# A change to a kernel

A Trainium2 kernel in raw Bass. Each change is traced through the code before it is run; then its result is given, and at the end why.

## The inputs

The reference program's inputs, by name, type and shape:

~~~text
x: float32 [3125, 64]
src: int32 [53125]
dst: int32 [53125]
edge_attr_64: float32 [53125, 64]
edge_weight: float32 [53125]
node_vec1: float32 [3125, 1]
node_vec1_n2: float32 [3125, 1]
L1_gnn_qTrans: float32 [64, 64]
L1_gnn_kTrans: float32 [64, 64]
L1_gnn_vTrans: float32 [64, 64]
L2_gnn_W_self: float32 [64, 64]
L2_gnn_b_self: float32 [64]
L2_gnn_W_neigh: float32 [64, 64]
L2_gnn_b_neigh: float32 [64]
L3_gnn_ps_w: float32 [1, 64]
~~~

## The kernel

This version passes the check below. Parts that the changes do not touch are left out, as marked.

~~~python
import concourse.bass as bass
from concourse import mybir
from contextlib import ExitStack
F32, F16, BF16, I32 = mybir.dt.float32, mybir.dt.float16, mybir.dt.bfloat16, mybir.dt.int32
SIZE = {F32: 4, I32: 4, F16: 2, BF16: 2}
ALU, ACT, AX = mybir.AluOpType, mybir.ActivationFunctionType, mybir.AxisListType
N, E, D = 3125, 53125, 64
P = 125
T = N // P
J = E // P
HEADS, HD = 4, D // 4
M1 = D + HEADS
TB = 7
NBANK = -(-T // TB)
K0, ALPHA, EPS = 10, 0.1, 1e-5
CJ = 25
ROUND = 12582912.0
L = 128
C = T + 1
Q = T * C
QT = -(-Q // L)
GSCALE = 4096.0
HSCALE = 2048.0
PSCALE = 4096.0
CH = 4
NCH = -(-T // CH)
JT = J // T
JP = JT + 1
BT = 5
W2 = 2 * C
JH = 9
TA = 14
AG = [4] * 6 + [2]
KG = [14, 12]
SU = 5
OW = L
CP = C // 2
CH2 = CP * L
TOP_W, TOP_CJ, TOP_N, NTOP = 3, 4, 5, 6
HALF = (T + 1) // 2
SPLIT = [(0, 120), (120, P)]
def graph_net(nc, x, src, dst, edge_attr, edge_weight, cj, ci,
              wq, wk, wv, w_self, b_self, w_neigh, b_neigh, ps_w, out):
    ctx = ExitStack()
    with ctx:
        def sb(name, shape, dt=F32):
            return ctx.enter_context(nc.sbuf_tensor(name, shape, dt))
        def sem(name):
            return ctx.enter_context(nc.semaphore(name))
        g_table = nc.dram_tensor("g_table", [N, D], F32).ap()
        kv_table = nc.dram_tensor("kv_table", [N, 2 * D], F32).ap()
        slot_rows = nc.dram_tensor("slot_rows", [3, Q * L], BF16).ap()
        w_table = nc.dram_tensor("w_table", [L * Q, 2], F32).ap()
        ohd_table = nc.dram_tensor("ohd_table", [T, L, CP * OW * 2], BF16).ap()
        ohs_table = nc.dram_tensor("ohs_table", [T, L, CP * OW * 2], BF16).ap()
        oht_table = nc.dram_tensor("oht_table", [T, L, 2 * CH2], BF16).ap()
        edge_place = nc.dram_tensor("edge_place", [E, 3], F32).ap()
# ... lines 58 to 62 left out
        turn_row = h_room[:, 0:CH2].bitcast(BF16).rearrange("p (u x) -> p u x", u=2)
# ... lines 64 to 70 left out
        sls_h = sb("sls_h", [L, Q], F16)
# ... lines 72 to 103 left out
            def __init__(self, at=0):
                self.at = at
# ... lines 106 to 130 left out
        def adj_oh_words(g, e, n):
            at = (2 * g + e) * KG[0] * OW // 2
            return hl_room[:, at:at + n * OW // 2].bitcast(BF16)
# ... lines 134 to 138 left out
        ohs_half = [w.rearrange("p (a r b) -> p a r b", a=n // 2, b=2) for w, n in zip(ohs_words, KG)]
# ... lines 140 to 220 left out
        parts2 = cv([P, T, 2, D], F16)
        def pairs(lanes, n):
            return lanes.rearrange("p (a b) -> p a b", b=2).unsqueeze(2).to_broadcast([L, n // 2, OW, 2])
        def nodes(n):
            return rep2[:, :, :].unsqueeze(1).to_broadcast([L, n // 2, OW, 2])
        ps = ctx.enter_context(nc.psum_tensor("ps", [L, 8, 512], F32))
        acc = ps[:, 2:2 + NBANK, :]
        EA_BLOCKS = -(-CJ * D // L)
        EA_GROUPS = [(c, a, min(4, EA_BLOCKS - a)) for c in range(J // CJ) for a in range(0, EA_BLOCKS, 4)]
        EA_RUN, EA_FLAG, EA_STD, EA_SORT = 8, 40, 44, 48
        EA_BETWEEN = (48, 50, 52, 54, 57, 59, 62, 64)
        EARLY = EA_FLAG // 4
        ea_v = edge_attr.rearrange("(p j) f -> p (j f)", p=P)
        class Sems(dict):
            def __missing__(self, name):
                self[name] = sem(name)
                return self[name]
        S = Sems()
        block = ctx.enter_context(nc.Block())
        PASSES = ["deg"] + ["l0"] * K0 + ["l1", "l2", "l3"]
        WIDTH = {"deg": 1, "l0": D, "l1": M1, "l2": D, "l3": D}
        GROUPS = {"l1": [2] * (C // 2), "l2": [6, 6, 6, 8], "l3": [6, 6, 6, 8]}
        BY_VEC, BY_ACT = 3, 1
        RING = 6
        BANKS = [0, 1, 6, 7]
        TURN = [(t, min(4, T - t)) for t in range(0, T, 4)]
        WAYS = "vavavav"
        PLAN = []
# ... lines 249 to 254 left out
        def turn(g):
            return sum(p[1] == PLAN[g][1] for p in PLAN[:g + 1])
        def made_by(g):
            return sum(p[0][2:] == "_x" for p in PLAN[:g + 1])
        def fill(layer, emit_h, emit_x):
            for g, (name, owner, first, n) in enumerate(PLAN):
                if name[:2] != layer:
                    continue
                if g >= len(BANKS):
                    nc.tensor.wait_ge(S["taken_" + PLAN[g - len(BANKS)][1]], turn(g - len(BANKS)))
                if name == layer + "_x":
                    h = PLAN.index(next(p for p in PLAN if p[0] == layer + "_h" and p[2] <= first < p[2] + p[3]))
                    nc.tensor.wait_ge(S["taken_" + PLAN[h][1]], turn(h))
                for k in range(n):
                    last = (emit_x if name == layer + "_x" else emit_h)(first + k, k, BANKS[g % len(BANKS)])
                last.then_inc(S["bank_full"], 1)
        def take(eng, me, layer, copy_h, use_x):
            for g, (name, owner, first, n) in enumerate(PLAN):
                if name == layer + "_h" and owner == me:
                    eng.wait_ge(S["bank_full"], g + 1)
                    copy_h(first, n, BANKS[g % len(BANKS)]).then_inc(S["taken_" + me], 1)
                if name == layer + "_x" and use_x is not None:
                    eng.wait_ge(S["bank_full"], g + 1)
                    if me == "v":
                        use_x(first, n, BANKS[g % len(BANKS)], made_by(g)).then_inc(S["taken_v"], 1)
                    else:
                        use_x(first, n, BANKS[g % len(BANKS)]).then_inc(S["high_made"], 1)
        def path(eng):
            eng.wait_ge(S["flag_ready"], 1)
            return eng.value_load(flag[0:1, 0:1], min_val=0, max_val=1)
        def one_hots_kept(eng):
            for u in range(2):
                for half in range(2):
                    eng.wait_ge(S[f"ohd_out{u}{half}"], 16 * ((T + 1 - u) // 2))
        LAST = 4
        KEPT = [0, 1, 2, 4]
        def kept_part(k):
            return sum(k >= a for a in KEPT) - 1
        ROOMS = 2
        SPREAD = 2
        def bank_of(m, q):
            return m + 4 if m < SPREAD and q % 2 else m
        def arrived(p, name, q, t, of=4):
            had = len(range(q, T, of)) if p == "l3" else 0
            return S[f"{name}{q}"], 16 * had + (t * 4 + (16 - 4 * (t % 4 if type(t) is int else q)))
        def tile_steps(eng, body, start=LAST, by=2):
            last = LAST
            for s in range(start):
                body(s, s % by, [k for k in range(last + 1) if k <= s])
            while (T - start) % by:
                body(start, start % by, range(last + 1))
                start += 1
            with eng.Fori(0, (T - start) // by) as i:
                for u in range(by):
                    body(i * by + (start + u), (start + u) % by, range(last + 1))
            for s in range(T, T + last):
                body(s, s % by, [k for k in range(last + 1) if s - k < T])
        def quad_steps(eng, body, start):
            last = LAST
            for s in range(start):
                body(s, s % 4, [k for k in range(last + 1) if k <= s], (s - 4) // 2)
            with eng.Fori(0, (T - start) // 4) as i:
                for u in range(4):
                    body(i * 4 + (start + u), (start + u) % 4, range(last + 1), i * 2 + (start + u - 4) // 2)
            for s in range(T, T + last):
                body(s, s % 4, [k for k in range(last + 1) if s - k < T], (s - 4) // 2)
        @block.sync
        def _(sp):
# ... lines 323 to 325 left out
            sp.wait_ge(S["psw2_clear"], 1)
            with nc.allow_non_contiguous_dma("two columns of the edge projection"):
                for e in range(2):
                    sp.dma_start(psw2[e * D:(e + 1) * D, CJ - 1 + e:CJ + e], ps_w.rearrange("o f -> f o")).then_inc(S["psw2_in"], 16)
# ... lines 330 to 341 left out
            sp.dma_start(w_table.rearrange("(r q) c -> r (q c)", r=L), blank).then_inc(S["w_cleared"], 16)
            with nc.allow_non_contiguous_dma("node vectors of one column"):
                sp.dma_start(cjs[:, :], cj.rearrange("(t p) o -> p (t o)", p=P)).then_inc(S["par_in"], 16)
                sp.dma_start(cis[:, :], ci.rearrange("(t p) o -> p (t o)", p=P)).then_inc(S["par_in"], 16)
            way = path(sp)
            def load_rows():
                sp.sem_inc(S["l1_ohT"], ROOMS)
                sp.sem_inc(S["l1_first"], ROOMS)
                def row(room, tab, d):
                    return sp.dma_start(room, slot_rows[tab, bass.ds(d * (C * L), C * L)].partition_broadcast(L))
                def body(d, par, on):
                    if 0 in on:
                        for e, tab in enumerate((1, 2)):
                            sp.wait_ge(S["l1_first" if e == 0 else "l1_ohT"], d + 1)
                            row(rows_l1[e][:, par], tab, d).then_inc(S[f"l1_row{e}{par}"], 16)
                    if 4 in on:
                        sp.wait_ge(S["l1_scat"], d - 3)
                        sp.dma_start(ohd_words[:, par], ohs_table[bass.ds(d - 4, 1)].rearrange("t p x -> p (t x)")
                                     ).then_inc(S[f"l1_ohd{par}"], 16)
                tile_steps(sp, body)
                sp.wait_ge(S["l1_ohT"], T + ROOMS)
            def load_one_hots(p):
                ng = len(GROUPS[p])
                def turned(d, q):
                    sp.dma_start(oht[q], oht_table[bass.ds(d, 1)].rearrange("t p x -> p (t x)")).then_inc(S[f"oht_in{q}"], 16)
                def odd(d, q):
                    sp.dma_start(odd_words[q // 2], ohd_table[bass.ds(d, 1)].rearrange("t p x -> p (t x)")).then_inc(S[f"odd_in{q}"], 16)
                def kept(k):
                    sp.dma_start(kept_ohd[:, k], ohd_table[2 * k]).then_inc(S[f"kept{kept_part(k)}"], 16)
                def body(d, q, on):
                    if 0 in on and not (type(d) is int and d < 4):
                        sp.wait_ge(S[p + "_gath"], (d - 1) * ng)
                        turned(d, q)
                    if 3 in on and q % 2 == 0 and not (type(d) is int and d < 8):
                        sp.wait_ge(S[p + "_scat"], d - 4)
                        odd(d - 3, (q + 1) % 4)
# ... lines 378 to 389 left out
                odd(3, 3)
                tile_steps(sp, body, 9, 4)
            def store_out():
                sp.wait_ge(S["out_ready"], 1)
                for a, b in SPLIT:
                    sp.dma_start(out.rearrange("(t p) f -> p t f", p=P)[a:b], xs[a:b, :, :]).then_inc(S["out_in"], 16)
                sp.wait_ge(S["out_in"], 32)
            with sp.If(way < 1):
                for a, b in SPLIT:
                    sp.dma_start(edge_place.rearrange("(p j) c -> p (j c)", p=P)[a:b], place[a:b].rearrange("p j c -> p (j c)")
                                 ).then_inc(S["place_out"], 16)
                sp.wait_ge(S["place_out"], 32)
                for a, b in ((0, 80), (80, BT * JT)):
                    sp.dma_start(placed[a:b], edge_place.rearrange("(b r p) c -> r b (p c)", r=BT * JT, p=P)[a:b]).then_inc(S["place_back"], 16)
                sp.wait_ge(S["rowT_ready"], 6)
                for e in range(3):
                    full = Q // L
                    sp.dma_start(slot_rows[e, 0:full * L * L].rearrange("(c q r) -> q c r", q=L, r=L),
                                 rowT[:, e, 0:full, :]).then_inc(S["rows_out"], 16)
                    sp.dma_start(slot_rows[e, full * L * L:Q * L].rearrange("(q r) -> q r", r=L),
                                 rowT[0:Q - full * L, e, full, :]).then_inc(S["rows_out"], 16)
                def keep_one_hots(d, u, at):
                    for half in range(2):
                        a = sum(KG[:half]) * OW
                        sp.wait_ge(S["adj_oh"], at + (2 * half + 2))
                        sp.dma_start(ohd_table[bass.ds(d, 1), :, a:a + KG[half] * OW].rearrange("t p x -> p (t x)"), dst_words[u][half]
                                     ).then_inc(S[f"ohd_out{u}{half}"], 16)
                with sp.Fori(0, T // 2) as i:
                    for u in range(2):
                        keep_one_hots(i * 2 + u, u, i * 8 + u * 4)
                keep_one_hots(T - 1, 0, (T - 1) * 4)
                sp.wait_ge(S["rows_out"], 96)
                sp.wait_ge(S["base_ready"], 1)
                sp.wait_ge(S["hl_ready"], NCH)
                def turn_half(t, half):
                    sp.wait_ge(S[f"turn_out{half}"], t * 16 + 16)
                    sp.dma_start(turn_row[:, half], slot_rows[0, bass.ds(t * (C * L) + half * CH2, CH2)].partition_broadcast(L)).then_inc(S[f"turn_in{half}"], 16)
                def keep_half(t, half):
                    a = sum(KG[:half]) * OW
                    sp.wait_ge(S["ohs_made"], t * 2 + (half + 1))
                    sp.dma_start(ohs_table[bass.ds(t, 1), :, a:a + KG[half] * OW].rearrange("t p x -> p (t x)"), ohs_words[half]
                                 ).then_inc(S[f"ohs_out{half}"], 16)
                    sp.wait_ge(S["turn_made"], t * 2 + (half + 1))
                    sp.dma_start(oht_table[bass.ds(t, 1), :, half * CH2:(half + 1) * CH2].rearrange("t p x -> p (t x)"), turn_row[:, half]
                                 ).then_inc(S[f"turn_out{half}"], 16)
                turn_half(0, 0)
                with sp.Fori(0, T - 1) as t:
                    turn_half(t, 1)
                    keep_half(t, 0)
                    turn_half(t + 1, 0)
                    keep_half(t, 1)
                turn_half(T - 1, 1)
                keep_half(T - 1, 0)
                keep_half(T - 1, 1)
                for half in range(2):
                    sp.wait_ge(S[f"turn_out{half}"], 16 * (T + 1))
                for half in range(2):
                    sp.wait_ge(S[f"ohs_out{half}"], 16 * (T + 1))
                for a, b in SPLIT:
                    sp.dma_start(xs[a:b, :, :], x.rearrange("(t p) f -> p t f", p=P)[a:b]).then_inc(S["x_back"], 16)
                sp.wait_ge(S["rows_out"], 96)
                sp.wait_ge(S["l0_done"], 1)
                load_rows()
                one_hots_kept(sp)
                sp.wait_ge(S["l1_agg"], 1)
                load_one_hots("l2")
                sp.wait_ge(S["l2_scat"], T + 2)
                load_one_hots("l3")
                store_out()
            with sp.Else():
                sp.dma_start(g_src, src.rearrange("(p j) -> p j", p=P)).then_inc(S["g_in"], 16)
                sp.dma_start(g_dst, dst.rearrange("(p j) -> p j", p=P)).then_inc(S["g_in"], 16)
                sp.dma_start(g_w, edge_weight.rearrange("(p j) -> p j", p=P)).then_inc(S["g_in"], 16)
                for c in range(J // CJ):
                    if c >= 2:
                        sp.wait_ge(S["g_ea_used"], c - 1)
                    sp.dma_start(ea[:, c % 2], ea_v[:, c * CJ * D:(c + 1) * CJ * D]).then_inc(S[f"g_ea_in{c % 2}"], 16)
                for n in range(K0):
                    sp.wait_ge(S["table_ready"], n + 1)
                    sp.dma_start(g_table.rearrange("(t p) f -> p t f", p=P), h[:, :, :]).then_inc(S["table_in"], 16)
                sp.wait_ge(S["table_ready"], K0 + 1)
                sp.dma_start(kv_table.rearrange("(t p) f -> p t f", p=P), kvs[:, :, D:]).then_inc(S["table_in"], 16)
                sp.dma_start(g_table.rearrange("(t p) f -> p t f", p=P), kvs[:, :, 0:D]).then_inc(S["table_in"], 16)
                sp.wait_ge(S["table_ready"], K0 + 2)
                sp.dma_start(g_table.rearrange("(t p) f -> p t f", p=P), h[:, :, :]).then_inc(S["table_in"], 16)
                sp.wait_ge(S["table_ready"], K0 + 3)
                sp.dma_start(g_table.rearrange("(t p) f -> p t f", p=P), h[:, :, :]).then_inc(S["table_in"], 16)
                store_out()
        @block.gpsimd
        def _(pool):
# ... lines 480 to 504 left out
            def gathers(n, p):
                k = 2 if p == "l1" else 1
                pool.wait_ge(S["table_in"], 16 * (n if p == "l0" else n + 1))
                with pool.Fori(0, J) as j:
                    pool.wait_ge(S["idx_ready"], n * J + 1 + j)
                    pool.sem_inc(S["gather_turn"], 1)
                    if p == "l1":
                        pool.indirect_dma_start(rows, None, kv_table, bass.IndirectOffsetOnAxis(idx_s, 0)).then_inc(S[f"gathered{n // 2}"], 16)
                        pool.indirect_dma_start(rows_q, None, g_table, bass.IndirectOffsetOnAxis(idx_d, 0)).then_inc(S[f"gathered{n // 2}"], 16)
                    else:
                        pool.indirect_dma_start(rows[:, 0:D], None, g_table, bass.IndirectOffsetOnAxis(idx_s, 0)).then_inc(S[f"gathered{n // 2}"], 16)
            with pool.If(way < 1):
                pool.wait_ge(S["pa_ready"], 1)
                pool.wait_ge(S["w_cleared"], 16)
                pool.wait_ge(S["wpa_ready"], 1)
                assert EARLY * CJ % SU == 0
                for g in range(J // SU):
                    if g * SU == EARLY * CJ:
# ... lines 523 to 531 left out
                pool.dma_start(wsl, w_table.rearrange("(r q) c -> r q c", r=L)).then_inc(S["wsl_in"], 16)
            with pool.Else():
                pool.wait_ge(S["g_free"], 1)
                pool.iota(node_i, pattern=[[1, N]], base=0, channel_multiplier=0).then_inc(S["g_pool"], 1)
                pool.memset(zeros, 0.0).then_inc(S["g_pool"], 1)
                for n in range(K0):
                    gathers(n + 1, "l0")
                gathers(K0 + 1, "l1")
                gathers(K0 + 2, "l2")
                gathers(K0 + 3, "l3")
        @block.scalar
        def _(act):
            def squares(n):
                for k, (a, b) in enumerate(((0, HALF), (HALF, T))):
                    act.wait_ge(S["centred"], 2 * n + k + 1)
                    act.activation(base[:, a:b, :], h[:, a:b, :], ACT.Square).then_inc(S["squared"], 1)
            def std_of_var(n):
                act.wait_ge(S["var_ready"], n)
                act.activation(std[:, :], var[:, :], ACT.Sqrt).then_inc(S["std_ready"], 1)
            def edge_layer(p):
                groups = GROUPS[p]
                ng = len(groups)
                m1 = 2 * M1 if p == "l1" else 2 * D
                if p == "l1":
# ... lines 556 to 561 left out
                    def rows(a, b):
                        for m in range(a, b):
                            act.wait_ge(S["l1_gath"], (s - 1) * ng + (2 * ng + m + 1))
                            if m == 0:
                                act.wait_ge(S["l1_val"], s)
                            act.activation(G1[:, 1 - par, 2 * m:2 * m + 2, :],
                                           ps[:, m % RING, 0:2 * 3 * D].rearrange("p (c f) -> p c f", c=2),
                                           ACT.Copy).then_inc(S["l1_rows"], 1)
# ... lines 570 to 603 left out
            def load_features(c):
                for a, b in SPLIT:
                    act.dma_start(ea_in[a:b, c % 2], ea_v[a:b, c * CJ * D:(c + 1) * CJ * D]).then_inc(S[f"ea_in{c % 2}"], 16)
            def turned_logits(c):
                act.wait_ge(S["ea_dot"], 4 * (c + 1))
                act.activation(zT[:, c], ps[0:CJ + 1, 7, 0:P], ACT.Copy).then_inc(S["z_turned"], 1)
            def turned_features(a, b):
                for g in range(a, b):
                    c, first, n = EA_GROUPS[g]
                    act.wait_ge(S["ea_T"], g + 1)
                    if g >= 2:
                        act.wait_ge(S["ea_dot"], g - 1)
                    act.activation(eaT[:, g % 2, 0:n * P], ps[:, 5 + g % 2, 0:n * P], ACT.Copy).then_inc(S["ea_turned"], 1)
                    if first + n == EA_BLOCKS and c + 2 < J // CJ:
                        load_features(c + 2)
                    if first == 0 and c and c != EARLY:
                        turned_logits(c - 1)
# ... lines 621 to 628 left out
            def turned_h(layer, to, x):
                take(act, "a", layer, lambda t, n, b: act.activation(
                    to[0:D, t:t + n, :], ps[0:D, b, 0:n * P].rearrange("p (t n) -> p t n", t=n), ACT.Copy), x)
            def chunks(i):
                for u in range(2):
                    for c in range(NCH):
                        n = u * NCH + c
                        act.wait_ge(S["mains"], i * (2 * NCH) + (n + 1))
                        act.wait_ge(S["combined"], i * (2 * NCH) + (n + 1))
                        w = min(CH, T - CH * c) * P
                        act.activation(part[:, n % 2, 0, 0:w], ps[:, c, 0:w], ACT.Copy, scale=1 / PSCALE).then_inc(S["part_high"], 1)
            with act.If(way < 1):
# ... lines 641 to 656 left out
                with act.Fori(0, T) as d:
# ... lines 658 to 662 left out
                    act.activation(adj[:, T - 1, bass.ds(d * P, P)], ps[0:P, 6, 0:P], ACT.Copy)
                    act.activation(spill[:, bass.ds(d, 1), :].rearrange("p s d -> p (s d)"), ps[0:P, 6, P:2 * P], ACT.Copy).then_inc(S["adj_taken"], 1)
                std_of_var(2)
                act.wait_ge(S["g_ready"], 1)
# ... lines 667 to 709 left out
        def _(vec):
            steps = [0]
            def step(ins):
                steps[0] += 1
                ins.then_inc(S["vec_step"], 1)
                vec.wait_ge(S["vec_step"], steps[0])
            class Chain:
                def __init__(self, name):
                    self.name, self.n = name, 0
                def __call__(self, ins, at=None):
                    self.n += 1
                    ins.then_inc(S[self.name], 1)
                    vec.wait_ge(S[self.name], self.n if at is None else at + self.n)
            def per_node(v):
                return v[:, :].unsqueeze(2).to_broadcast([P, T, D])
            n_norms = [0]
            def std_from_act():
                n_norms[0] += 1
                vec.wait_ge(S["std_ready"], n_norms[0])
            def first_norm():
                step(vec.tensor_reduce(mean[:, :], xs[:, :, :], AX.X, ALU.add))
                step(vec.tensor_scalar(mean[:, :], mean[:, :], 1.0 / D, None, ALU.mult))
                step(vec.tensor_tensor(h[:, :, :], xs[:, :, :], per_node(mean), ALU.subtract))
                step(vec.tensor_tensor(base[:, :, :], h[:, :, :], h[:, :, :], ALU.mult))
                step(vec.tensor_reduce(var[:, :], base[:, :, :], AX.X, ALU.add))
                vec.tensor_scalar(var[:, :], var[:, :], 1.0 / D, EPS, ALU.mult, ALU.add).then_inc(S["var_ready"], 1)
                std_from_act()
                step(vec.reciprocal(rstd[:, :], std[:, :]))
                step(vec.scalar_tensor_tensor(h[:, :, :], h[:, :, :], 0.0, per_node(rstd), ALU.max, ALU.mult))
# ... lines 739 to 759 left out
            def gather_aggregate(p):
# ... lines 761 to 763 left out
                with vec.Fori(0, J) as j:
                    vec.wait_ge(S["scattered"], b + j + 1)
                    here, there, here_f = (g_src, g_dst, g_srcf) if p == "l1" else (g_dst, g_src, g_dstf)
                    vec.tensor_copy(idx_d, here[:, bass.ds(j, 1)])
                    vec.tensor_copy(idx_s, there[:, bass.ds(j, 1)]).then_inc(S["idx_ready"], 1)
                    vec.tensor_scalar(hit, node_f, here_f[:, bass.ds(j, 1)], None, ALU.is_equal).then_inc(S["hit_ready"], 1)
                    if p == "deg":
                        vec.memset(msg[:, 0:1], 1.0).then_inc(S["msg_ready"], 1)
                    else:
                        vec.wait_ge(S[f"gathered{n // 2}"], (16 * J if n % 2 and n > 1 else 0) + k + j * k)
                    if p == "l0":
                        vec.tensor_copy(msg[:, 0:D], rows[:, 0:D]).then_inc(S["msg_ready"], 1)
                    if p == "l2":
                        vec.tensor_scalar(msg[:, 0:D], rows[:, 0:D], g_w[:, bass.ds(j, 1)], None, ALU.mult).then_inc(S["msg_ready"], 1)
                    if p == "l3":
                        vec.tensor_scalar(msg[:, 0:D], rows[:, 0:D], g_pa[:, bass.ds(j, 1)], None, ALU.mult).then_inc(S["msg_ready"], 1)
                    if p == "l1":
                        vec.tensor_tensor(qk, rows[:, 0:D], rows_q, ALU.mult).then_inc(S["qk_step"], 1)
# ... lines 782 to 796 left out
            def turned_h(layer, to, x):
                take(vec, "v", layer, lambda t, n, b: vec.tensor_copy(
                    to[0:D, t:t + n, :], ps[0:D, b, 0:n * P].rearrange("p (t n) -> p t n", t=n)), x)
            def low_qkv(t, n, b, made):
                vec.wait_ge(S["high_made"], made)
                return vec.tensor_tensor(parts[:, t:t + n, 1, :], ps[0:P, b, 0:n * 3 * D].rearrange("p (t n) -> p t n", t=n),
                                         parts[:, t:t + n, 0, :], ALU.subtract)
            def self_and_low(t, n, b, made):
                both = ps[0:P, b, 0:n * 2 * D].rearrange("p (t n) -> p t n", t=n)
                vec.wait_ge(S["high_made"], made)
                vec.tensor_tensor(xs[:, t:t + n, :], xs[:, t:t + n, :], both[:, :, 0:D], ALU.add)
                return vec.tensor_tensor(parts2[:, t:t + n, 1, :], both[:, :, D:], parts2[:, t:t + n, 0, :], ALU.subtract)
            def copied_qkv(t, n, b, made):
                return vec.tensor_copy(kvs[:, t:t + n, :], ps[0:P, b, 0:n * 3 * D].rearrange("p (t n) -> p t n", t=n))
            def self_and_neighbours(t, n, b, made):
                both = ps[0:P, b, 0:n * 2 * D].rearrange("p (t n) -> p t n", t=n)
                vec.tensor_tensor(xs[:, t:t + n, :], xs[:, t:t + n, :], both[:, :, 0:D], ALU.add)
                return vec.tensor_copy(h[:, t:t + n, :], both[:, :, D:])
# ... lines 815 to 821 left out
                def ohT_of(s, par, e):
                    if e == 0:
                        vec.wait_ge(S["l1_gath"], s * ng + ng)
                    vec.wait_ge(S[f"l1_row{e}{par}"], s * 8 + (16 - 8 * par))
                    vec.tensor_scalar(ohT[:, par, e], rows_l1[e][0:P, par], lane[0:P, :], None, ALU.is_equal
                                      ).then_inc(S["l1_ohT" if e else "l1_first"], 1)
# ... lines 828 to 954 left out
            def degree_norm():
                vec.tensor_copy(var[:, :], deg[:, :]).then_inc(S["var_ready"], 1)
                std_from_act()
                vec.reciprocal(rdeg[:, :], deg[:, :])
                step(vec.reciprocal(norm[:, :], std[:, :]))
            def attention_sum():
                step(vec.tensor_tensor(h[:, :, :].rearrange("p t (a d) -> p t a d", a=HEADS),
                                       agg[:, 0:T, 0:D].rearrange("p t (a d) -> p t a d", a=HEADS),
                                       agg[:, 0:T, D:M1].unsqueeze(3).to_broadcast([P, T, HEADS, HD]), ALU.mult))
                step(vec.tensor_tensor(xs[:, :, :], xs[:, :, :], h[:, :, :], ALU.add))
            def add_sums():
                step(vec.tensor_tensor(h[:, :, :], agg[:, 0:T, 0:D], per_node(coef), ALU.mult))
                step(vec.tensor_tensor(xs[:, :, :], xs[:, :, :], h[:, :, :], ALU.add))
            before = steps[0], n_norms[0]
            with vec.If(way < 1):
# ... lines 970 to 1011 left out
                def column(c):
                    return ps[0:P, c, 0:J].rearrange("p (t k) -> p t k", k=JT)
# ... lines 1014 to 1018 left out
                def sort_tile(t, par):
                    def over(tab, n):
                        return tab[:, bass.ds(t, 1), :].rearrange("p t (a b) -> p (t a) b", b=2).unsqueeze(2).to_broadcast([P, JP // 2, n, 2])
                    def numbers(n):
                        return rep2[0:P, 0:n, :].unsqueeze(1).to_broadcast([P, JP // 2, n, 2])
                    vec.wait_ge(S["to_slot"], t + 1)
                    vec.tensor_tensor(hit_col, numbers(W2), over(col_c, W2), ALU.is_equal).then_inc(S["hit_col"], 1)
                    vec.wait_ge(S["sorted"], t + 1)
                    vec.tensor_tensor(to_lane[par], numbers(L), over(lane_c, L), ALU.is_equal).then_inc(S["to_lane"], 1)
                    vec.wait_ge(S["hit_col"], t + 1)
                    vec.tensor_tensor(to_col[par], hit_col, over(load_c, W2), ALU.mult).then_inc(S["to_slot"], 1)
                vec.sem_inc(S["to_slot"], 1)
                with vec.Fori(0, T // 2) as i:
                    for u in range(2):
                        sort_tile(i * 2 + u, u)
# ... lines 1034 to 1043 left out
                fast(vec.tensor_scalar(sl, sl, -1.0, None, ALU.add))
                fast(vec.tensor_scalar(bits, sl, -1.0, None, ALU.is_equal))
                fast(vec.tensor_tensor(dl, dl, bits, ALU.subtract))
                vec.tensor_copy(sl_h[:, :], sl)
                vec.tensor_copy(dl_h[:, :], dl)
                for tab, tab_s in ((sl, sl_s), (dl, dl_s)):
                    by_tile = tab[:, :].rearrange("p (d c) -> p c d", c=C)
                    vec.tensor_copy(tab_s[:, :, 0:T], by_tile[:, 0:T, :])
                    fast(vec.tensor_copy(tab_s[:, :, T], by_tile[:, T, :]))
                fast(vec.tensor_copy(sls_h[:, :].rearrange("p (s c) -> p s c", c=C), sl_s))
                vec.sem_inc(S["slots_ready"], 1)
                def one_hots(d, half, u, out=None):
                    c, n = sum(KG[:half]), KG[half]
                    vec.tensor_tensor(src_oh[half], nodes(n), pairs(sl_h[:, bass.ds(d * C + c, n)], n), ALU.is_equal).then_inc(S["adj_oh"], 1)
                    if out is not None:
                        vec.wait_ge(S[f"ohd_out{u}{half}"], out)
                    vec.tensor_tensor(dst_oh[u][half], nodes(n), pairs(dl_h[:, bass.ds(d * C + c, n)], n), ALU.is_equal).then_inc(S["adj_oh"], 1)
                vec.wait_ge(S["pa_ready"], 2)
                one_hots(0, 0, 0)
                one_hots(0, 1, 0)
                def next_tile(i, u, out):
                    vec.wait_ge(S["adj_used"], i + 1)
                    one_hots(i + 1, 0, 1 - u, out)
                    vec.wait_ge(S["adj_mm"], i * 7 + 14)
                    one_hots(i + 1, 1, 1 - u, out)
                next_tile(0, 0, None)
                next_tile(1, 1, 16)
                with vec.Fori(0, (T - 3) // 2) as i:
                    for u in range(2):
                        next_tile(i * 2 + (u + 2), u, i * 16 + (16 + 16 * u))
# ... lines 1074 to 1079 left out
                fast(vec.tensor_scalar(coef[:, :], norm[:, :], GSCALE, None, ALU.mult))
                fast(vec.tensor_tensor(h[:, :, :], h[:, :, :], per_node(coef), ALU.mult))
                vec.sem_inc(S["g_ready"], 1)
                one_hots_kept(vec)
                fast(vec.tensor_copy(hl[0:P, 0, :, 0:D], h[:, :, :]))
                fast(vec.tensor_tensor(hl[0:P, 0, :, D:], h[:, :, :], hl[0:P, 0, :, 0:D], ALU.subtract))
                fast(vec.tensor_scalar(coef[:, :], rdeg[:, :], (1 - ALPHA) * PSCALE, None, ALU.mult))
                vec.wait_ge(S["rows_out"], 96)
                fast(vec.memset(part[:, :, :, CH * P:], 0.0))
                vec.sem_inc(S["mains_taken"], NCH)
                vec.sem_inc(S["hl_ready"], NCH)
                vec.sem_inc(S["sums_read"], 1)
                vec.wait_ge(S["base_ready"], 1)
                def low_sums(i, n):
                    c = n % NCH
                    w = min(CH, T - CH * c) * P
                    vec.wait_ge(S["part_high"], i * (2 * NCH) + (n + 1))
                    vec.scalar_tensor_tensor(part[:, n % 2, 1, 0:w], ps[:, c, 0:w], 1 / PSCALE, part[:, n % 2, 0, 0:w],
                                             ALU.mult, ALU.subtract).then_inc(S["mains_taken"], 1)
                def new_nodes(i, n, last):
                    u, c = n // NCH, n % NCH
                    k = min(CH, T - CH * c)
                    t = slice(CH * c, CH * c + k)
                    turned = ps[0:P, 7, 0:k * D].rearrange("p (t f) -> p t f", t=k)
                    to = h[:, t, :] if last else h_new[:, 0:k, :]
                    if last and c == 0:
                        for half in range(2):
                            vec.wait_ge(S[f"turn_out{half}"], 16 * (T + 1))
                    vec.wait_ge(S["combined"], i * (2 * NCH) + (n + 3))
                    vec.wait_ge(S["hl_ready"], i * (2 * NCH) + (n + NCH))
                    vec.tensor_tensor(to, turned, coef[:, t].unsqueeze(2).to_broadcast([P, k, D]), ALU.mult
                                      ).then_inc(S["sums_read"], 1)
                    vec.wait_ge(S["sums_read"], i * (2 * NCH) + (n + 2))
                    vec.tensor_tensor(to, to, base[:, t, :], ALU.add).then_inc(S["g_step"], 1)
                    vec.wait_ge(S["g_step"], i * (4 * NCH) + (2 * n + 1))
                    vec.tensor_copy(hl[0:P, 1 - u, t, 0:D], to).then_inc(S["g_step"], 1)
                    vec.wait_ge(S["g_step"], i * (4 * NCH) + (2 * n + 2))
                    vec.tensor_tensor(hl[0:P, 1 - u, t, D:], to, hl[0:P, 1 - u, t, 0:D], ALU.subtract
                                      ).then_inc(S["hl_ready"], 1)
                def scatter_one_hots(t, k):
                    j, half = k // 2, k % 2
                    c, n = sum(KG[:half]), KG[half]
                    vec.wait_ge(S[f"ohs_out{half}"], (t + j) * 16 + 16)
                    vec.tensor_tensor(ohs_half[half], nodes(n), pairs(sls_h[:, bass.ds((t + j) * C + c, n)], n), ALU.is_equal
                                      ).then_inc(S["ohs_made"], 1)
                def gather_one_hots(t, k):
                    j, half = k // 2, k % 2
                    vec.wait_ge(S[f"turn_in{half}"], (t + j) * 16 + 16)
                    vec.tensor_scalar(turn_row[:, half], turn_row[:, half], lane[:, :], None, ALU.is_equal).then_inc(S["turn_made"], 1)
                for half in range(2):
                    vec.sem_inc(S[f"ohs_out{half}"], 16)
                    vec.sem_inc(S[f"turn_out{half}"], 16)
                def two_iterations(i, more):
                    for n in range(2 * NCH):
                        u, c = n // NCH, n % NCH
                        turn = c == NCH - 1
                        if turn:
                            new_nodes(i, n, not more and u == 1)
                        if more or n + 1 < 2 * NCH:
                            low_sums(i, n + 1)
                        if not turn:
                            new_nodes(i, n, not more and u == 1)
                        if c != NCH - 2:
                            k = u * (NCH - 1) + (c if c < NCH - 2 else c - 1)
                            if more or k < 2 * T - STAGED * (K0 // 2 - 1):
                                scatter_one_hots(i * (STAGED // 2), k)
                                gather_one_hots(i * (STAGED // 2), k)
                STAGED = 2 * (NCH - 1)
                low_sums(0, 0)
                with vec.Fori(0, K0 // 2 - 1) as i:
                    two_iterations(i, True)
                two_iterations(K0 // 2 - 1, False)
                vec.wait_ge(S["hl_ready"], (K0 + 1) * NCH)
                vec.sem_inc(S["l0_done"], 1)
                vec.wait_ge(S["x_back"], 32)
                fast(vec.tensor_scalar(coef[:, :], std[:, :], 1.0 / GSCALE, None, ALU.mult))
                fast(vec.tensor_tensor(h[:, :, :], h[:, :, :], per_node(coef), ALU.mult))
                step(vec.tensor_tensor(xs[:, :, :], xs[:, :, :], h[:, :, :], ALU.add))
                layer_norm(0)
                turned_h("l1", hT, low_qkv)
                vec.sem_inc(S["parts_ready"], 1)
                edge_layer("l1", fast)
                fast(vec.tensor_scalar(agg[:, 0:T, D:M1], agg[:, 0:T, D:M1], 1 / GSCALE, 1e-8, ALU.mult, ALU.add))
                fast(vec.reciprocal(agg[:, 0:T, D:M1], agg[:, 0:T, D:M1]))
                fast(vec.tensor_scalar(agg[:, 0:T, D:M1], agg[:, 0:T, D:M1], backs[0:P, 0:1], None, ALU.mult))
                attention_sum()
                layer_norm(1)
                vec.wait_ge(S["ones_rows"], 1)
                turned_h("l2", hT2, self_and_low)
                vec.sem_inc(S["parts_ready"], 1)
                vec.wait_ge(S["wsl_in"], 16)
                edge_layer("l2", fast)
                fast(vec.tensor_scalar(coef[:, :], rdeg[:, :], backs[0:P, 1:2], None, ALU.mult))
                add_sums()
                layer_norm(2, cjs)
                vec.wait_ge(S["last_high"], 1)
                fast(vec.scalar_tensor_tensor(parts2[:, :, 1, :], h, fits[0:P, TOP_CJ:TOP_CJ + 1], parts2[:, :, 0, :], ALU.mult, ALU.subtract))
                vec.sem_inc(S["parts_ready"], 1)
                edge_layer("l3", fast)
                fast(vec.tensor_scalar(coef[:, :], cis[:, :], backs[0:P, 2:3], None, ALU.mult))
                add_sums()
                vec.sem_inc(S["out_ready"], 1)
            steps[0], n_norms[0] = before
            with vec.Else():
                gen = Chain("gen_step")
                vec.sem_inc(S["g_free"], 1)
                vec.sem_inc(S["scattered"], 1)
                vec.sem_inc(S["w2_ready"], 1)
                first_norm()
# ... lines 1189 to 1205 left out
                gen(vec.tensor_scalar(coef[:, :], norm[:, :], 1 - ALPHA, None, ALU.mult))
                for it in range(K0):
                    vec.tensor_tensor(h[:, :, :], h[:, :, :], per_node(norm), ALU.mult).then_inc(S["table_ready"], 1)
                    gather_aggregate("l0")
# ... lines 1210 to 1240 left out
        def _(pe):
            passes = [0]
            def gather_aggregate(p):
# ... lines 1244 to 1247 left out
                for q in range(NBANK):
                    pe.matmul(acc[0:P, q, :], zeros[:, 0:P], zeros, start=True, stop=True)
                with pe.Fori(0, J) as j:
                    pe.wait_ge(S["msg_ready"], b + 1 + j)
                    pe.wait_ge(S["hit_ready"], b + 1 + j)
# ... lines 1253 to 1258 left out
            def attention_inputs():
                pe.wait_ge(S["h_ready"], 1)
                fill("l1", lambda t, k, b: pe.transpose(ps[0:D, b, k * P:(k + 1) * P], h[:, t, :], ident[0:P, 0:P]),
                     lambda t, k, b: pe.matmul(ps[0:P, b, k * 3 * D:(k + 1) * 3 * D], hT[:, t, :], wqkv[:, :], start=True, stop=True))
            def layer2_inputs(n):
                pe.wait_ge(S["h_ready"], n)
                pe.wait_ge(S["ones_rows"], 1)
                fill("l2", lambda t, k, b: pe.transpose(ps[0:D, b, k * P:(k + 1) * P], h[:, t, :], ident[0:P, 0:P]),
                     lambda t, k, b: pe.matmul(ps[0:P, b, k * 2 * D:(k + 1) * 2 * D], hT2[:, t, :], w2[:, :], start=True, stop=True))
            def edge_layer(p, n_parts):
                groups = GROUPS[p]
                ng = len(groups)
                w = 3 * D if p == "l1" else D
                m1 = 2 * M1 if p == "l1" else 2 * D
# ... lines 1273 to 1275 left out
                def gather1(t, par, m, c, n):
# ... lines 1277 to 1280 left out
                    for k in range(c, c + n):
                        o = (k - c) * w
                        for i in range(2):
                            rhs = parts[:, k, i, D:3 * D] if k < T else \
                                parts[:, bass.ds(t, 1), i, D:3 * D].rearrange("p t f -> p (t f)")
                            pe.matmul(ps[:, m % RING, o:o + 2 * D], ohT[:, par, 0, k * L:(k + 1) * L], rhs,
                                      start=(i == 0), stop=(i == 1))
# ... lines 1288 to 1308 left out
                def scatter1(t, par):
                    pe.wait_ge(S[f"l1_ohd{par}"], t * 8 + (16 - 8 * par))
                    pe.wait_ge(S["l1_low"], t + 3)
                    pe.wait_ge(S["l1_sums"], t + 1)
                    for k in range(C):
                        last = pe.matmul(ps[:, RING + par, 0:m1], ohd[par][:, k // 2, :, k % 2], msg1[:, par, k, :],
                                         start=(k == 0), stop=(k == C - 1))
                    last.then_inc(S["l1_scat"], 1)
# ... lines 1317 to 1332 left out
                def layer1(s, par, on):
                    c = 0
                    for m, n in enumerate(groups):
                        if 1 in on:
                            gather1(s - 1, 1 - par, m, c, n)
                        if 4 in on and m == RING - 1:
                            scatter1(s - 4, par)
                        c += n
                def layer23(s, q, on, pair_no):
                    if 4 in on:
                        scatter23(s - 4, q, pair_no)
                    c = 0
                    for m, n in enumerate(groups):
                        if 1 in on:
                            gather23(s - 1, (q + 3) % 4, m, c, n)
                        c += n
# ... lines 1349 to 1354 left out
            def edge_turn(g):
                c, first, n = EA_GROUPS[g]
                if first == 0:
                    pe.wait_ge(S[f"ea_in{c % 2}"], 32 * (c // 2 + 1))
                if g >= 2:
                    pe.wait_ge(S["ea_turned"], g - 1)
                for k in range(n):
                    w = min(L, CJ * D - (first + k) * L)
                    last = pe.transpose(ps[0:w, 5 + g % 2, k * P:(k + 1) * P], ea_in[:, c % 2, (first + k) * L:(first + k) * L + w],
                                        ident[0:P, 0:P])
                last.then_inc(S["ea_T"], 1)
            def edge_dot(g):
                c, first, n = EA_GROUPS[g]
                pe.wait_ge(S["ea_turned"], g + 1)
                if first == 0 and c:
                    pe.wait_ge(S["z_turned"], c)
                for k in range(n):
                    block = first + k
                    w = min(L, CJ * D - block * L)
                    at = CJ - 1 - 2 * block
                    last = pe.matmul(ps[0:CJ + 1, 7, 0:P], psw2[0:w, at:at + CJ + 1], eaT[0:w, g % 2, k * P:(k + 1) * P],
                                     start=(block == 0), stop=(block == EA_BLOCKS - 1))
                last.then_inc(S["ea_dot"], 1)
            def edge_logits(a, b):
                for g in range(a, b):
                    edge_turn(g)
                    if g and g != EA_FLAG:
                        edge_dot(g - 1)
# ... lines 1383 to 1417 left out
                def sort_tile(t, par, early, late):
                    pe.wait_ge(S["to_slot"], t + 2)
                    pe.wait_ge(S["to_lane"], t + 1)
                    for k in range(JT):
                        first, bank = early if k < JH else late
                        o = first * C if bank == 3 else (first - (TA - 1)) * C
                        last = pe.matmul(ps[:, bank, bass.ds(o, W2)], to_lane[par][:, k // 2, :, k % 2], to_col[par][:, k // 2, :, k % 2],
                                         start=False, stop=True, skip_group_check=True)
                    last.then_inc(S["sorted"], 1)
                def sort_tiles(first, n, bank):
                    with pe.Fori(0, n // 2) as i:
                        for u in range(2):
                            sort_tile(i * 2 + (first + u), (first + u) % 2, (i * 2 + (first + u - 1), bank), (i * 2 + (first + u), bank))
# ... lines 1431 to 1457 left out
                    def degree(k):
                        half, at = (0, k) if k < KG[0] else (1, k - KG[0])
                        return pe.matmul(ps[:, 7, bass.ds(d, 1)], dst_oh[u][half][:, at // 2, :, at % 2], ones_b[:, :], start=(k == 0), stop=(k == C - 1))
# ... lines 1461 to 1482 left out
                def combine(n, odd, c):
                    pe.wait_ge(S["mains_taken"], n + (NCH + 1))
                    pe.wait_ge(S["sums_read"], n + 1)
                    for k in range(min(CH, T - CH * c)):
                        for e in range(2):
                            last = pe.matmul(ps[:, 7, k * D:(k + 1) * D], part[:, odd, e, k * P:k * P + L], pair[:, :],
                                             start=(e == 0), stop=(e == 1))
                    last.then_inc(S["combined"], 1)
# ... lines 1491 to 1532 left out
_INS = ['x', 'src', 'dst', 'edge_attr_64', 'edge_weight', 'node_vec1', 'node_vec1_n2', 'L1_gnn_qTrans',
        'L1_gnn_kTrans', 'L1_gnn_vTrans', 'L2_gnn_W_self', 'L2_gnn_b_self', 'L2_gnn_W_neigh',
        'L2_gnn_b_neigh', 'L3_gnn_ps_w']
def kernel(**inputs):
# ... lines 1537 to 1542 left out
    for name in _INS:
        a = _np.ascontiguousarray(inputs[name])
        arrays[f"in_{name}_dram"] = a
        args.append(nc.dram_tensor(f"in_{name}_dram", a.shape, _mybir.dt.from_np(a.dtype), kind="ExternalInput").ap())
    args.append(nc.dram_tensor("out_dram", (N, D), F32, kind="ExternalOutput").ap())
# ... lines 1548 to 1551 left out
~~~

## The check

Each version is built for the chip and then run in the instruction-level simulator with its race detector on. The run must end, and the outputs must be finite and agree with the reference within bounds. A version can fail by a data race, a semaphore race, a deadlock, NaN or inf, wrong values, a read of memory that it has not written, or a refusal by the build. The simulator fills memory that was never written with NaN and refuses most reads of bytes that still belong to an earlier tile. The race detector takes semaphore waits and drains, with what follows from them, as order. Queue order serves between TensorE's matmuls and transposes, except in the row-tile case below; on another engine it does not order a compute instruction's write after an earlier compute instruction's read, whatever the distance. It also counts as data races, when nothing orders them, two engines on one PSUM bank and 32-partition quadrant, reads included; two matmuls from different row tiles of one tiling mode into one bank and quadrant; and two Pool instructions in which different Q7 cores both read or both write the same 16 partitions, the cores being counted from each operand's start partition. A wait on an engine's compute instruction covers its earlier compute instructions. Most reads of SBUF or PSUM bytes last written under another tensor's name are refused, padding included.

## Change 1, to the kernel above

~~~diff
--- before.py
+++ after.py
@@ -1139,12 +1139,12 @@
                             low_sums(i, n + 1)
                         if not turn:
                             new_nodes(i, n, not more and u == 1)
-                        if c != NCH - 2:
-                            k = u * (NCH - 1) + (c if c < NCH - 2 else c - 1)
-                            if more or k < 2 * T - STAGED * (K0 // 2 - 1):
-                                scatter_one_hots(i * (STAGED // 2), k)
-                                gather_one_hots(i * (STAGED // 2), k)
-                STAGED = 2 * (NCH - 1)
+                        if c in STAGES:
+                            k = u * len(STAGES) + STAGES.index(c)
+                            scatter_one_hots(i * len(STAGES), k)
+                            gather_one_hots(i * len(STAGES), k)
+                STAGES = (0, 1, 3, 4, 6)
+                assert K0 * len(STAGES) == 2 * T
                 low_sums(0, 0)
                 with vec.Fori(0, K0 // 2 - 1) as i:
                     two_iterations(i, True)
~~~

### Trace

1. The diff has one hunk, in the Vector block.
   - In `two_iterations`, the guard `c != NCH - 2` becomes `c in STAGES`. It sets which chunks carry `scatter_one_hots` and `gather_one_hots`.
   - `k` changes from `u * (NCH - 1) + ...` to `u * len(STAGES) + STAGES.index(c)`.
   - The guard `more or k < 2 * T - STAGED * (K0 // 2 - 1)` is removed.
   - The tile base changes from `i * 6` to `i * 5`. `STAGED = 12` becomes `STAGES = (0, 1, 3, 4, 6)` with an assert.
   - Touched: `ohs_half`, `turn_row`, `ohs_made`, `turn_made`, and the waits on `ohs_out*`, `turn_in*` and, by position, `turn_out*`.

2. Constants: T = 3125/125 = 25, NCH = ceil(25/4) = 7, K0 = 10. The assert reads 10 * 5 == 50, which holds. `STAGES` is assigned after the `def` but before the first call of `two_iterations`, so the closure finds it. The build gets past this place.

3. Is each half tile made exactly once, in order? Old: four loop trips of 12 make 48, and the last call makes k = 0 and 1, for 50 in all. New: five calls of 10 make 50.
   - Trip i = 0: u = 0 gives k = 0..4 at c = 0, 1, 3, 4, 6, and u = 1 gives k = 5..9. Tiles are j = 0..4, halves alternating.
   - Trip i = 2 covers tiles 10..14.
   - The last call, i = 4, covers tiles 20..24.
   
   Half tile number 2t + half matches SP's `sp.wait_ge(S["ohs_made"], t * 2 + (half + 1))` and the same form on `turn_made`. Coverage and indices are right, and `(t + j) * C + c` ends inside Q at t + j = 24.

4. Can the loop trips stall against SP? SP issues `turn_half(0, 0)`, then per t `turn_half(t, 1)`, `keep_half(t, 0)`, `turn_half(t + 1, 0)`, `keep_half(t, 1)`. Vector's `ohs_out{half}` wait at tile t asks for 16t + 16, met by the initial 16 plus t stores. The `turn_in{half}` wait asks for 16t + 16, met by load t. That load needs `turn_out{half}` at 16t + 16, again t stores. Each depends only on earlier Vector work, so trips 0 to 3 advance.

5. Where is `turn_row` reused? It is `h_room[:, 0:CH2].bitcast(BF16)`, and the last iteration writes `h[:, t, :]`. For that, `new_nodes` holds `if last and c == 0:` then `vec.wait_ge(S[f"turn_out{half}"], 16 * (T + 1))`, that is 416 on both halves. `last` is `not more and u == 1`, so the wait sits in the final call at n = 7 (u = 1, c = 0). Did all 50 halves precede it before the change? Yes: the last two, k = 0 and 1, fell at u = 0, c = 0 and 1. The removed guard and the 12-per-trip pace gave that.

6. The new final call, i = 4:
   - Before it, four trips gave `turn_made` = 40 and `ohs_made` = 40.
   - u = 0: c = 0, 1, 3, 4, 6 add k = 0..4, so both counts reach 45. That is tiles 20 and 21 whole, and half 0 of tile 22.
   - n = 7: c = 0 is not `NCH - 1`, so `low_sums(4, 8)` comes first, then `new_nodes(4, 7, True)`, and only afterwards `scatter_one_hots` with k = 5.
   
   So Vector meets the 416 wait with `turn_made` at 45.

7. Can `turn_out0` reach 416 there? It starts at 16 from `vec.sem_inc(S[f"turn_out{half}"], 16)` and gains 16 per `keep_half(t, 0)`. Half 0 of tiles 0..22 gives 16 + 23 * 16 = 384. The next `keep_half(22, 1)` first waits on `ohs_made` >= 46, which only Vector's k = 5 supplies. SP stops there, with `turn_out1` at 16 + 22 * 16 = 368. No printed line besides `keep_half` and the two initial increments raises these counts on this path.

8. Might Vector pass the wait and run later work? The wait is in Vector's own instruction stream, before k = 5. Semaphores are the only link between engines, as the Trainium skill says in its architecture overview, so nothing after the wait can feed SP. The cycle is Vector waiting for SP's stores of tiles 22 to 24, and SP waiting for Vector's one-hots of tile 22 half 1.

9. Is anything met earlier? The operands and buffers of the two functions are unchanged, and their `ohs_out` and `turn_in` waits move with them. PE's and ACT's `iteration` and `chunks` pace on counts such as `mains`, `combined` and `hl_ready`, which are untouched. The PE `iteration` body is left out and stays unguessed. `low_sums` and `new_nodes` keep their order, so no new race shows before the stall.

10. Weighing: coverage and indexing are correct, but the halves are now spread past the point that waits for all of them. The cycle does not depend on timing and is met on every schedule of the `way < 1` path, in the last pair of iterations. The forecast is a hang.

Verdict before the run: it deadlocks (chance of passing: 3 in 100).

### Result

The version deadlocked.

~~~text
DeadlockException: Deadlock detected!
simulate(): machine quiescent with 40 timeline(s) still parked — deadlock:
  core 0 I-15529: parked on SemWait { wait: SyncWait { sync_type: semaphore, id: 124, ant_name: Some("ohs_made"), wait_mode: sem_ge_reg, wait_value: None, wait_reg: Some("SP_tmp_193") }, receive_overhead_ns: 0 }
  core 0 I-1985: parked on SemWait { wait: SyncWait { sync_type: semaphore, id: 129, ant_name: Some("l0_done"), wait_mode: sem_ge_imm, wait_value: Some(1), wait_reg: None }, receive_overhead_ns: 8 }
  core 0 I-2657: parked on SemWait { wait: SyncWait { sync_type: semaphore, id: 194, ant_name: Some("mains"), wait_mode: sem_ge_reg, wait_value: None, wait_reg: Some("Activation_tmp_2654") }, receive_overhead_ns: 4 }
  core 0 I-5211: parked on SemWait { wait: SyncWait { sync_type: semaphore, id: 120, ant_name: Some("turn_out0"), wait_mode: sem_ge_imm, wait_value: Some(416), wait_reg: None }, receive_overhead_ns: 11 }
  core 0 I-9452: parked on SemWait { wait: SyncWait { sync_type: semaphore, id: 245, ant_name: Some("sums_read"), wait_mode: sem_ge_imm, wait_value: Some(65), wait_reg: None }, receive_overhead_ns: 29 }
[cut]
~~~

## Trying a fix

Steps 6 and 7 found it: Vector is parked on `turn_out0` at 416, SP on `ohs_made`. PE's `sums_read` 65 is the addition `new_nodes(4, 7, True)` withholds. With the 416 wait on both `turn_out` counts kept at n = 7, all ten last halves must precede it; the wait is there because `turn_row` overlaps the `h` that the last iteration writes.

~~~diff
--- before.py
+++ after.py
@@ -1140,8 +1140,9 @@
                         if not turn:
                             new_nodes(i, n, not more and u == 1)
-                        if c in STAGES:
-                            k = u * len(STAGES) + STAGES.index(c)
-                            scatter_one_hots(i * len(STAGES), k)
-                            gather_one_hots(i * len(STAGES), k)
+                        if c in STAGES and (more or u == 0):
+                            at = STAGES.index(c)
+                            for k in ((u * len(STAGES) + at,) if more else (2 * at, 2 * at + 1)):
+                                scatter_one_hots(i * len(STAGES), k)
+                                gather_one_hots(i * len(STAGES), k)
                 STAGES = (0, 1, 3, 4, 6)
                 assert K0 * len(STAGES) == 2 * T
~~~

The final call now makes k = 0 to 9 in pairs at u = 0, so both made counts reach 50 before n = 7 and SP can store every half, bringing both `turn_out` counts to 416. The loop keeps five halves per iteration. Each waited load or store needs only earlier halves, so pairing adds no cycle. The remaining risk is a left-out alias of `ohs_words` with something used late in u = 0, which seems unlikely. Chance of passing: 91 in 100.

The patched version passed the check.

The pass confirms the cure: ten last halves now precede the 416 wait, which stays. Five stages per iteration survives in eight; the ninth carries ten and the tenth none, so the even spread is given up in the last pair only. It was not run on a chip. The forecast guessed at a left-out alias of `ohs_words`; the run reported no fault there.

## Why change 1 failed

A wait for a full total must stand, in its engine's stream, after all the work of that engine that the total needs. The rule comes from the code's wait order and the message. Before the change, the last two halves came at u = 0, c = 0 and 1 of the last call, ahead of the wait. A chip, whose engines synchronize only through semaphores, would hang too (not run).

The trace in hindsight. The forecast was right, and steps 6 and 7 decided it. Step 9 left PE's `iteration` unguessed because its body is left out; the failing run reached the final pair with no earlier failure reported, and the patched version, which moves only stages of the last call, passed. The verdict itself rested on printed lines.

To carry over. When producer work is spread over more loop iterations, count how much has been issued before each wait that demands the full total in the same engine's stream; a correct overall total does not show that the last pieces come before that wait.
